# A change to a kernel

A Trainium2 kernel in raw Bass for eight cores. Each change is traced through the code before it is run; then its result is given, and at the end why.

## The inputs

From the reference program:

~~~python
kernel_name = 'mk_sandwich_d1_jaxref_4096_1839da'
def setup_inputs(seed: int = 0):
    np.random.seed(seed)
    _w = jnp.asarray
    def _L0_attn_setup():
        import math
        import jax, jax.numpy as jnp
        import numpy as np
        NUM_HEADS = 32
        HIDDEN = 4096
        HEAD_DIM = HIDDEN // NUM_HEADS
        NEG_INF = -1e+30
        def _alibi_slopes(n: int) -> jnp.ndarray:
            cp2 = 2 ** math.floor(math.log2(n))
            base = 2.0 ** (-2.0 ** (-(math.log2(cp2) - 3)))
            slopes = base ** np.arange(1, cp2 + 1, dtype=np.float64)
            if cp2 != n:
                extra_base = 2.0 ** (-2.0 ** (-(math.log2(2 * cp2) - 3)))
                rem = min(cp2, n - cp2)
                extra = extra_base ** np.arange(1, 1 + 2 * rem, 2, dtype=np.float64)
                slopes = np.concatenate([slopes, extra])
            return jnp.asarray(slopes, dtype=jnp.float32)
        key = jax.random.key(seed)
        k1, k2, k3 = jax.random.split(key, 3)
        B, S = (2, 2048)
        hidden_states = jax.random.normal(k1, (B, S, HIDDEN), dtype=jnp.float32)
        Wqkv = jax.random.normal(k2, (HIDDEN, NUM_HEADS * HEAD_DIM + 2 * HEAD_DIM), dtype=jnp.float32) * 0.02
        Wo = jax.random.normal(k3, (HIDDEN, HIDDEN), dtype=jnp.float32) * 0.02
        return {'hidden_states': hidden_states, 'Wqkv': Wqkv, 'Wo': Wo}
    _L0_attn_in = _L0_attn_setup()
    def _L0_ffn_setup():
        import jax, jax.numpy as jnp
        import numpy as np
        import math
        D = 4096
        TOKENS = (4, 2048)
        P = 0.8
        def conn_dense(kernel, x):
            w = jnp.where(kernel, jnp.asarray(1.0, x.dtype), jnp.asarray(-1.0, x.dtype))
            return x @ w
        def ei_dense(x, kernel, scale, p):
            in_dim = x.shape[-1]
            ne = round(in_dim * p)
            x_exc = x[..., :ne]
            x_inh = x[..., ne:]
            xx = jnp.concatenate([x_exc, -p / (1.0 - p) * x_inh], axis=-1)
            return scale * conn_dense(kernel, xx)
        key = jax.random.key(seed)
        ks = jax.random.split(key, 4)
        x = jax.random.normal(ks[0], (*TOKENS, D), dtype=jnp.float32)
        k0 = jax.random.bernoulli(ks[1], 0.5, (D, D))
        k1 = jax.random.bernoulli(ks[2], 0.5, (D, D))
        k2 = jax.random.bernoulli(ks[3], 0.5, (D, D))
        s = jnp.asarray(1.0 / math.sqrt(D), dtype=jnp.float32)
        return {'x': x, 'k0': k0, 's0': s, 'k1': k1, 's1': s, 'k2': k2, 's2': s}
    _L0_ffn_in = _L0_ffn_setup()
    _d = {
        "L0_attn_hidden_states": _L0_attn_in["hidden_states"],
        "L0_attn_Wqkv": _L0_attn_in["Wqkv"],
        "L0_attn_Wo": _L0_attn_in["Wo"],
        "L0_ffn_k0": _L0_ffn_in["k0"],
        "L0_ffn_s0": _L0_ffn_in["s0"],
        "L0_ffn_k1": _L0_ffn_in["k1"],
        "L0_ffn_s1": _L0_ffn_in["s1"],
        "L0_ffn_k2": _L0_ffn_in["k2"],
        "L0_ffn_s2": _L0_ffn_in["s2"],
    }
    _x0 = _d["L0_attn_hidden_states"]
    _d["L0_attn_hidden_states"] = jax.random.normal(jax.random.fold_in(jax.random.key(seed), 1), (8, 2048, 4096), dtype=_x0.dtype)
    del _x0
    return _d
~~~

## The kernel

This version passes the check below. Parts that the changes do not touch are left out, as marked.

~~~python
import functools
import math
import contextlib
import numpy as np
import ml_dtypes
import concourse.bass as bass
import concourse.mybir as mybir
from concourse.bass_utils import run_bass_kernel_spmd
F32 = mybir.dt.float32
BF16 = mybir.dt.bfloat16
U8 = mybir.dt.uint8
AF = mybir.ActivationFunctionType
ALU = mybir.AluOpType
D = 4096
S = 2048
NH = 32
HD = 128
NE = 3277
TB = 512
NB = 4
EPS = 1e-5
SCALE = float(np.float32(HD ** -0.5))
NEG = -1e30
EI = -4.0
NS = 4
S0, S1 = 2, 3
PV0 = 4
VW = 132
T0 = 6
def _slopes():
    base = 2.0 ** (-2.0 ** (-(math.log2(32) - 3)))
    return [float(np.float32(base ** (h + 1))) for h in range(NH)]
SLOPES = _slopes()
def _tier(h):
    if h < 4:
        return 64
    if h < 8:
        return 128
    if h < 12:
        return 256
    return 512
def _subtiles(h, qq, kt):
    qs = max(0, kt * 128 - qq * 512)
    T = _tier(h)
    qg0 = qq * 512 + qs
    qg_end = (qq + 1) * 512
    subs = []
    q = qg0
    while q < qg_end:
        q_hi = min(qg_end, (q // T + 1) * T)
        subs.append((q - qg0, q_hi - q, kt * 128 - (q_hi - 1)))
        q = q_hi
    return qs, 512 - qs, subs
def _plan_ebias():
    cols = {}
    for h in range(NH):
        for qq in range(4):
            for kt in range(4 * qq + 4):
                for _, _, delta in _subtiles(h, qq, kt)[2]:
                    cols.setdefault((h, delta), len(cols))
    tab = np.zeros((128, max(1, len(cols))), dtype=np.float32)
    p = np.arange(128, dtype=np.float64)
    for (h, delta), c in cols.items():
        tab[:, c] = (SLOPES[h] * (p + delta)).astype(np.float32)
    return cols, tab
EB_COLS, EB_TAB = _plan_ebias()
ORDER = [("qkv", 0), ("wo", 0),
         ("qkv", 1), ("f1", 0), ("f2", 0), ("f3", 0), ("wo", 1),
         ("qkv", 2), ("f1", 1), ("f2", 1), ("f3", 1), ("wo", 2),
         ("qkv", 3), ("f1", 2), ("f2", 2), ("wo", 3), ("f3", 2),
         ("f1", 3), ("f2", 3), ("f3a", 3), ("f3b", 3)]
LN_AT = {("wo", 0): [(0, 1)], ("qkv", 1): [(1, 0)], ("wo", 1): [(0, 2)],
         ("qkv", 2): [(1, 1)], ("wo", 2): [(0, 3)], ("qkv", 3): [(1, 2)],
         ("f3", 2): [(1, 3)]}
LN2_AT = {("wo", 1): 0, ("wo", 2): 1, ("f1", 3): 2}
ATT_AT = {("f1", 0): 1, ("f1", 1): 2, ("f1", 2): 3}
QKV_ORDER = [32, 33] + list(range(32))
NTILES = {"qkv": 34, "wo": 32, "f1": 32, "f2": 32, "f3": 32, "f3a": 32, "f3b": 32}
LAYER = {"f1": 0, "f2": 1, "f3": 2, "f3a": 2, "f3b": 2}
ROWS = {"f3a": (0, 1), "f3b": (2, 3)}
def rows_of(stage):
    return ROWS.get(stage[0], (0, 1, 2, 3))
BASE, AFFB, EVAB, EVDB = {}, {}, {}, {}
_n = _a = _ea = _ed = 0
for _st in ORDER:
    BASE[_st], AFFB[_st], EVAB[_st], EVDB[_st] = _n, _a, _ea, _ed
    _n += NTILES[_st[0]]
    _a += 32 if _st[0] in LAYER else 0
    if _st[0] == "qkv":
        _ea += 34
    elif _st[0] not in ("f1", "f2"):
        _ea += 8 * len(rows_of(_st))
    _ed += 32 if _st[0] in ("f1", "f2") else 0
NT_ALL = _n
LNI = {(0, 0): 0}
# ... lines 96 to 98 left out
XUSE = []
# ... lines 100 to 104 left out
XI = {use: n for n, use in enumerate(XUSE)}
N1 = {use: n for n, use in enumerate([x for x in XUSE if x[0] == 1])}
N2 = {use: n for n, use in enumerate([x for x in XUSE if x[0] == 2])}
RQ = {}
for _tl in range(4):
    RQ["x", 0, 0, _tl] = len(RQ)
for _st in ORDER:
    if _st[0] == "qkv" and _st[1] > 0:
        RQ["y", _st[1] - 1] = len(RQ)
    if _st == ("f3", 2):
# ... lines 115 to 121 left out
RQ["f", 3, 1] = len(RQ)
def att_steps(i):
    return [(h, kt) for h in range(NH) for kt in range(4 * i + 4)]
def step_weight(i, h, kt):
    qs, wd, subs = _subtiles(h, i, kt)
    return max(wd + 140 * len(subs), 652)
@functools.lru_cache(None)
def att_due(i):
    steps, turn, move = {}, {}, {}
    n = len(att_steps(i))
    cost = [step_weight(i, h, kt) for h, kt in att_steps(i)] + [652, 652]
    for j in range(n + 2):
        if i == 0:
            at = 16 * (4 + j // 4) + 4 * (j % 4) + 1
        else:
            at = 1002 * sum(cost[:j]) // sum(cost)
        steps.setdefault((at // 16, at % 16), []).append(j)
        h = head_end(i, j - 2)
        if h is not None:
            m = at + 4
            while m % 16 not in (6, 7, 8, 9):
                m += 1
            turn.setdefault((m // 16, m % 16), []).append(h)
            move.setdefault((m // 16, m % 16 + 2), []).append(h)
    return steps, turn, move
def head_end(i, j):
    steps = att_steps(i)
    if 0 <= j < len(steps) and steps[j][1] == 4 * i + 3:
        return steps[j][0]
    return None
LATE0 = {123: (29, 0), 127: (30, 1), 130: (31, T0)}
NO_ATT = ({}, {}, {})
ATT_BASE = {}
_j = 0
for _i in range(4):
    ATT_BASE[_i] = _j
    _j += len(att_steps(_i))
def diag_count(i):
    return sum(NH * 4 for _ in range(i))
def t_slots(stage):
    if stage in LN2_AT:
        return [5 + 4 * tl for tl in range(4)], [3 + 4 * tl for tl in range(4)]
    if stage[0] == "qkv" and stage[1] > 1:
        return [9 + 6 * tl for tl in range(4)], [7 + 6 * tl for tl in range(4)]
    return [6 + 6 * tl for tl in range(4)], [4 + 6 * tl for tl in range(4)]
def build_program():
    nc = bass.Bass("TRN2", target_bir_lowering=False)
    x_h = nc.dram_tensor("x", [S, D], F32, kind="ExternalInput").ap()
    wq_h = nc.dram_tensor("wq", [34, 128, D], F32, kind="ExternalInput").ap()
    wo_h = nc.dram_tensor("wo", [32, 128, D], F32, kind="ExternalInput").ap()
    k_h = [nc.dram_tensor(f"k{n}", [32, 128, D], U8, kind="ExternalInput").ap()
           for n in range(3)]
    sv_h = nc.dram_tensor("svals", [1, 4], F32, kind="ExternalInput").ap()
    id_h = nc.dram_tensor("ident", [128, 128], BF16, kind="ExternalInput").ap()
    onr_h = nc.dram_tensor("onesrow", [1, 128], F32, kind="ExternalInput").ap()
    tri_h = nc.dram_tensor("tri", [128, 128], F32, kind="ExternalInput").ap()
    cs_h = nc.dram_tensor("cs", [128, 1], F32, kind="ExternalInput").ap()
    eb_h = nc.dram_tensor("ebias", [128, EB_TAB.shape[1]], F32,
                          kind="ExternalInput").ap()
    x1_h = nc.dram_tensor("x1sp", [S, D], F32, kind="Internal").ap()
    wqb_h = nc.dram_tensor("wqb", [34, 128, D], BF16, kind="Internal").ap()
    wob_h = nc.dram_tensor("wob", [32, 128, D], BF16, kind="Internal").ap()
    out_h = nc.dram_tensor("out", [S, D], F32, kind="ExternalOutput").ap()
    ctx = contextlib.ExitStack()
    def sbt(name, shape, dt):
        return ctx.enter_context(nc.sbuf_tensor(name, shape, dt))
    Xb = sbt("Xb", [128, 32 * TB], BF16)
    Qb = sbt("Qb", [128, 32 * TB], BF16)
    Ub = sbt("Ub", [128, 32 * TB], BF16)
    Vx = sbt("Vx", [128, 32 * TB], BF16)
    KT = sbt("KT", [128, S], BF16)
    Vb = sbt("Vb", [128, 16, VW], BF16)
    wst = sbt("wst", [128, NS, D], BF16)
    xf = sbt("xf", [128, D], F32)
    zn = sbt("zn", [128, D], BF16)
    PT = sbt("PT", [128, 4, TB], BF16)
    At = sbt("At", [128, 2, 4, 128], BF16)
    rc = sbt("rc", [128, 4], F32)
    eb = sbt("eb_sb", [128, EB_TAB.shape[1]], F32)
    idt = sbt("idt", [128, 128], BF16)
    onr = sbt("onr", [1, 128], F32)
    tri = sbt("tri_sb", [128, 128], F32)
    cs = sbt("cs_sb", [128, 1], F32)
    sv1 = sbt("sv1", [1, 4], F32)
    svec = sbt("svec", [128, 12], F32)
    cst = sbt("cst", [128, 2], F32)
    bnx = sbt("bnx", [128, 2, 8, 6], F32)
    mvx = sbt("mvx", [128, 2, 2], F32)
    lnx = sbt("lnx", [128, 2, 4], F32)
    rsx = sbt("rsx", [128, 2], F32)
    bny = sbt("bny", [128, 4, 8, 6], F32)
    mvy = sbt("mvy", [128, 4, 2], F32)
    rsy = sbt("rsy", [128, 4], F32)
    c1 = sbt("c1", [128, 4, 4], F32)
    bnf = sbt("bnf", [128, 4, 8, 6], F32)
    mvf = sbt("mvf", [128, 4, 2], F32)
    rsf = sbt("rsf", [128, 4], F32)
    cc = sbt("cc", [128, 4], F32)
    cm = sbt("cm", [128, 4], F32)
    pb = [ctx.enter_context(nc.psum_tensor(f"pb{n}", [128, 512], F32))
          for n in range(8)]
    pt = {n: pb[n].ap().bitcast(BF16).rearrange("p (c n) -> p c n", n=128)
          for n in (0, 1, T0, T0 + 1)}
    def sem(name):
        return ctx.enter_context(nc.semaphore(name))
    sCon = sem("sCon")
    sIni = sem("sIni")
    sSv = sem("sSv")
    sX0 = [sem(f"sX0_{n}") for n in range(4)]
    sX3 = [sem(f"sX3_{n}") for n in range(4)]
    sR3 = sem("sR3")
    sO3 = sem("sO3")
    sOUT3 = sem("sOUT3")
    sW = [sem(f"sW{n}") for n in range(NS)]
    sCvt = sem("sCvt")
    sAff = sem("sAff")
    sTile = sem("sTile")
    sEvA = sem("sEvA")
    sEvD = sem("sEvD")
    sST = sem("sST")
    sMSK = sem("sMSK")
    sEXP = sem("sEXP")
    sPV = sem("sPV")
    sNM = sem("sNM")
    sAT = sem("sAT")
    sATe = sem("sATe")
    sMv = sem("sMv")
    sRs = sem("sRs")
    sZN = sem("sZN")
    sTr = sem("sTr")
    sTev = sem("sTev")
    sXL = [sem("sXL0"), sem("sXL1")]
    sX1 = sem("sX1")
    sX1S = [sem("sX1S0"), sem("sX1S1")]
    sO2 = sem("sO2")
    sOUT = [sem("sOUT0"), sem("sOUT1")]
    def fm(buf, c):
        return buf[:, c * TB:(c + 1) * TB]
    def tm(buf, tl, lo, hi):
        return buf[:, tl * D + lo:tl * D + hi]
    def t_dst(buf, r, tl):
        return buf[:, :].rearrange("p (c n) -> p c n", n=TB)[
            :, r * 8:r * 8 + 8, tl * 128:(tl + 1) * 128]
    def rows32(lo, hi, tl):
        half = (lo, hi)[tl // 2].ap().bitcast(F32)
        return half[:, (tl % 2) * D:(tl % 2 + 1) * D]
    LN_DST = {0: Vx, 1: Xb}
    def ln_dst(kind, i):
        return Qb if (kind, i) == (1, 3) else LN_DST[kind]
    class Once:
        def __init__(self, e):
            self.e = e
            self.seen = {}
        def wait_ge(self, s, v):
            if v > self.seen.get(id(s), 0):
                self.seen[id(s)] = v
                self.e.wait_ge(s, v)
    with ctx:
        with nc.Block() as blk:
            @blk.gpsimd
            def _(gp):
                ncvt = nf = 0
                for stage in ORDER:
                    kind, i = stage
                    if stage == ("wo", 1):
                        gp.wait_ge(sCvt, 16 * 66)
                    for p in range(NTILES[kind]):
                        n = BASE[stage] + p
                        if kind == "qkv":
                            src = (wq_h if i < 2 else wqb_h)[QKV_ORDER[p]]
                        elif kind == "wo":
                            src = (wo_h if i < 1 else wob_h)[p]
                        else:
                            src = k_h[LAYER[kind]][p]
                        if n in (0, 2):
                            gp.wait_ge(sX0[n + 1], 32)
                        if n >= NS:
                            gp.wait_ge(sTile, n - NS + 1)
                        gp.dma_start(out=wst[:, n % NS, :], in_=src
                                     ).then_inc(sW[n % NS], 16)
                        if kind in LAYER and i == 0:
                            nf += 1
                            if ncvt < nf * 66 // 96:
                                if ncvt < 32:
                                    gp.dma_start(out=wob_h[ncvt], in_=wo_h[ncvt]
                                                 ).then_inc(sCvt, 16)
                                else:
                                    gp.dma_start(out=wqb_h[ncvt - 32],
                                                 in_=wq_h[ncvt - 32]
                                                 ).then_inc(sCvt, 16)
                                ncvt += 1
                gp.wait_ge(sOUT[0], 16 * len(N2))
                gp.wait_ge(sOUT[1], 16 * len(N2))
                gp.wait_ge(sOUT3, 16 * 8)
            @blk.sync
            def _(sy):
                for tl in range(4):
                    for hf in range(2):
                        sy.dma_start(out=rows32(Ub, Xb, tl)[:, hf * 2048:(hf + 1) * 2048],
                                     in_=x_h[tl * 128:(tl + 1) * 128,
                                             hf * 2048:(hf + 1) * 2048]
                                     ).then_inc(sX0[tl], 16)
                    if tl == 0:
                        for dst, src in ((idt[:], id_h), (onr[:], onr_h), (sv1[:], sv_h),
                                         (tri[:], tri_h), (cs[:], cs_h), (eb[:], eb_h)):
                            sy.dma_start(out=dst, in_=src).then_inc(sCon, 16)
                sy.wait_ge(sTile, 8)
                for u, use in enumerate(XUSE):
                    kind, i, tl = use
                    row = i * TB + tl * 128
                    src = x1_h if kind == 2 else x_h
                    for hf in range(2):
                        if u > 0:
                            pk, pi, ptl = XUSE[u - 1]
                            if pk < 2:
                                sy.wait_ge(sZN, 4 * LNI[pk, pi] + ptl + 1)
                            if pk == 1:
                                sy.wait_ge(sX1S[hf], 16 * (N1[XUSE[u - 1]] + 1))
                            if pk == 2:
                                sy.wait_ge(sOUT[hf], 16 * (N2[XUSE[u - 1]] + 1))
                        sy.dma_start(out=xf[:, hf * 2048:(hf + 1) * 2048],
                                     in_=src[row:row + 128,
                                             hf * 2048:(hf + 1) * 2048]
                                     ).then_inc(sXL[hf], 16)
                    for hf in range(2):
                        if kind == 1:
                            sy.wait_ge(sX1, 2 * N1[use] + hf + 1)
                            sy.dma_start(out=x1_h[row:row + 128,
                                                  hf * 2048:(hf + 1) * 2048],
                                         in_=xf[:, hf * 2048:(hf + 1) * 2048]
                                         ).then_inc(sX1S[hf], 16)
                        if kind == 2:
                            sy.wait_ge(sO2, 2 * N2[use] + hf + 1)
                            sy.dma_start(out=out_h[row:row + 128,
                                                   hf * 2048:(hf + 1) * 2048],
                                         in_=xf[:, hf * 2048:(hf + 1) * 2048]
                                         ).then_inc(sOUT[hf], 16)
                for tl in range(4):
                    sy.wait_ge(sTile, BASE[("f1", "f2")[tl // 2], 3] + 32)
                    for hf in range(2):
                        if tl == 0:
                            sy.wait_ge(sX1S[hf], 16 * len(N1))
                        row = 3 * TB + tl * 128
                        sy.dma_start(out=rows32(Qb, Ub, tl)[:, hf * 2048:(hf + 1) * 2048],
                                     in_=x1_h[row:row + 128, hf * 2048:(hf + 1) * 2048]
                                     ).then_inc(sX3[tl], 16)
                for tl in range(4):
                    for hf in range(2):
                        row = 3 * TB + tl * 128
                        sy.wait_ge(sO3, 2 * tl + hf + 1)
                        sy.dma_start(out=out_h[row:row + 128, hf * 2048:(hf + 1) * 2048],
                                     in_=rows32(Qb, Ub, tl)[:, hf * 2048:(hf + 1) * 2048]
                                     ).then_inc(sOUT3, 16)
            @blk.tensor
            def _(t):
                tw = Once(t)
                free = {}
                def bank(b):
                    if b in free:
                        tw.wait_ge(*free[b])
                    return pb[b]
                def weight(stage, p):
                    n = BASE[stage] + p
                    if stage[0] in LAYER:
                        tw.wait_ge(sAff, AFFB[stage] + p + 1)
                    else:
                        tw.wait_ge(sW[n % NS], 16 * (n // NS + 1))
                    return wst[:, n % NS, :]
                def pv(i, j):
                    h, kt = att_steps(i)[j]
                    qs, wd, _ = _subtiles(h, i, kt)
                    g = ATT_BASE[i] + j
                    hh = i * NH + h
                    tw.wait_ge(sEXP, g + 1)
                    for q in range(qs // 128, 4):
                        if kt == 0:
                            bank(PV0 + q)
                        m = t.matmul(pb[PV0 + q][:, 0:129],
                                     PT[:, g % 4, q * 128 - qs:q * 128 - qs + 128],
                                     Vb[:, kt, 0:129],
                                     start=(kt == 0), stop=(kt == 4 * i + q))
                        if kt == 4 * i + q:
                            free[PV0 + q] = (sNM, 4 * hh + q + 1)
                    m.then_inc(sPV, 1)
                def att_transpose(i, h, b):
                    hh = i * NH + h
                    tw.wait_ge(sNM, 4 * hh + 4)
                    bank(b)
                    for q in range(4):
                        m = t.transpose(pt[b][:, q, :], At[:, hh % 2, q, :], idt[:])
                    m.then_inc(sAT, 1)
                    free[b] = (sATe, hh + 1)
                def att(i, j):
                    if j >= 2:
                        pv(i, j - 2)
                    steps = att_steps(i)
                    if j >= len(steps):
                        return
                    h, kt = steps[j]
                    qs, wd, _ = _subtiles(h, i, kt)
                    g = ATT_BASE[i] + j
                    tw.wait_ge(sEvA, EVAB["qkv", i] + 2 + h + 1)
                    bank(S0 + g % 2)
                    t.matmul(pb[S0 + g % 2][:, 0:wd],
                             KT[:, kt * 128:(kt + 1) * 128],
# ... lines 427 to 429 left out
                def transposes(kind, i, tl, r):
                    L = 4 * LNI[kind, i] + tl
                    rows = tm(Qb, tl, 0, D) if L < 4 else zn[:, :]
                    tw.wait_ge(sZN, L + 1)
                    b = T0 + r % 2
                    bank(b)
                    for c in range(8):
                        m = t.transpose(pt[b][:, c, :],
                                        rows[:, (r * 8 + c) * 128:
                                             (r * 8 + c + 1) * 128], idt[:])
                    m.then_inc(sTr, 1)
                    free[b] = (sTev, 4 * L + r + 1)
                def beside(stage, p, r):
                    for kind, i in LN_AT.get(stage, []):
                        for tl, slot in enumerate(t_slots(stage)[0]):
                            if slot == p:
                                transposes(kind, i, tl, r)
                def first_kv(tl):
                    tw.wait_ge(sTev, 4 * tl + 4)
                    for p in range(2):
                        w = weight(("qkv", 0), p)
                        for c in range(32):
                            xs = Vx[:, c * TB + tl * 128:c * TB + tl * 128 + 128]
# ... lines 453 to 456 left out
                        if tl == 3:
                            m.then_inc(sTile, 1)
                            free[p] = (sEvA, p + 1)
                def feature_major(stage, src, due, ai, off, fo):
                    kind, i = stage
                    for p in range(2 if stage == ("qkv", 0) else 0, NTILES[kind]):
                        w = weight(stage, p)
                        b = (BASE[stage] + p) % 2
                        bank(b)
                        if fo == 33 and p == 1:
                            for tl in range(4):
                                for c in range(32):
                                    m = t.matmul(
                                        pb[b][:, tl * 128:(tl + 1) * 128],
                                        src[:, c * TB + tl * 128:
                                            c * TB + tl * 128 + 128],
                                        w[:, c * 128:(c + 1) * 128],
# ... lines 474 to 476 left out
                        else:
                            for c in range(32):
                                if kind == "f2" and p == 0 and c >= 29:
                                    tw.wait_ge(sEvD, EVDB["f1", i] + c + 1)
                                m = t.matmul(pb[b][:, :],
                                             w[:, c * 128:(c + 1) * 128],
                                             fm(src, c),
                                             start=(c == 0), stop=(c == 31))
                                if c == 31:
# ... lines 486 to 488 left out
                                if c % 2 == 1:
                                    for j in due[0].get((off + p, c // 2), []):
                                        att(ai, j)
                                    for h in due[1].get((off + p, c // 2), []):
                                        att_transpose(ai, h, 1 - b)
                        if kind == "qkv":
                            free[b] = (sEvA, EVAB[stage] + p + 1)
                        else:
                            free[b] = (sEvD, EVDB[stage] + p + 1)
                def token_major(stage, src):
                    kind, i = stage
                    rows = rows_of(stage)
                    for s in range(8):
                        for g in range(4):
# ... lines 503 to 509 left out
                            for ri, tl in enumerate(rows):
# ... lines 511 to 513 left out
                                for ii in range(8):
                                    c = g * 8 + ii
                                    m = t.matmul(
                                        pb[b][:, :],
                                        src[:, c * TB + tl * 128:
                                            c * TB + tl * 128 + 128],
                                        w[:, ii * 512:(ii + 1) * 512],
# ... lines 521 to 525 left out
                                beside(stage, p, tl)
                            if stage == ("wo", 0) and p == 0:
                                att_transpose(0, *LATE0[130])
                t.wait_ge(sCon, 6 * 16)
# ... lines 530 to 539 left out
                for stage in ORDER:
                    kind, i = stage
                    if kind == "qkv":
                        tw.wait_ge(sTev, 16 * (LNI[0, i] + 1))
                        feature_major(stage, Vx, att_due(0) if i == 0 else NO_ATT, 0, 0, 33)
# ... lines 545 to 561 left out
            def _(v):
# ... lines 563 to 566 left out
                v.memset(Vb[:, :, 128:129], 1.0)
                def affine_to(kidx):
                    while done["aff"] < kidx:
                        a = done["aff"]
                        st = [x for x in ORDER if x[0] in LAYER
                              and AFFB[x] <= a < AFFB[x] + 32][0]
                        n = BASE[st] + a - AFFB[st]
                        vw.wait_ge(sW[n % NS], 16 * (n // NS + 1))
                        v.tensor_scalar(wst[:, n % NS, :], wst[:, n % NS, :],
                                        2.0, -1.0, ALU.mult, ALU.add
                                        ).then_inc(sAff, 1)
                        done["aff"] = a + 1
                def row_stats(use):
                    kind, i, tl = use
                    L = 4 * LNI[kind, i] + tl
                    rows = rows32(Ub, Xb, tl) if L < 4 else xf
                    for j in range(8):
                        v.bn_stats(bnx[:, L % 2, j, :], rows[:, j * 512:(j + 1) * 512])
                    v.drain()
                    v.bn_aggr(mvx[:, L % 2, :],
                              bnx[:, L % 2, :, :].rearrange("p a b -> p (a b)")
                              ).then_inc(sMv, 1)
                def normalise(use):
                    kind, i, tl = use
                    L = 4 * LNI[kind, i] + tl
                    vw.wait_ge(sRs, RQ["x", kind, i, tl] + 1)
                    rows, dst = xf[:, :], zn[:, :]
                    if L < 4:
                        rows, dst = rows32(Ub, Xb, tl), tm(Qb, tl, 0, D)
                    else:
                        vw.wait_ge(sTr, 4 * L)
                    v.tensor_scalar(dst, rows, mvx[:, L % 2, 0:1],
                                    rsx[:, L % 2:L % 2 + 1],
                                    ALU.subtract, ALU.mult).then_inc(sZN, 1)
                def ln0(i):
                    for tl in range(4):
                        use = (0, i, tl)
                        vw.wait_ge(sXL[0], 16 * (XI[use] + 1))
                        vw.wait_ge(sXL[1], 16 * (XI[use] + 1))
                        row_stats(use)
                        yield
                        normalise(use)
                        yield
# ... lines 610 to 628 left out
                def final_constants(key, i, lo, hi):
                    vw.wait_ge(sRs, RQ[key] + 1)
                    v.scalar_tensor_tensor(cm[:, lo:hi], mvf[:, lo:hi, 0], -1.0,
                                           rsf[:, lo:hi], ALU.mult, ALU.mult)
                    v.drain()
                    v.tensor_tensor(cc[:, lo:hi], cm[:, lo:hi], c1[:, i, lo:hi], ALU.add)
                    v.drain()
                def last_residual(rows):
                    final_constants(("f", 3, rows[0] // 2), 3, rows[0], rows[-1] + 1)
                    for tl in rows:
                        vw.wait_ge(sX3[tl], 32)
                        for hf in range(2):
                            lo, hi = hf * 2048, (hf + 1) * 2048
                            x1 = rows32(Qb, Ub, tl)[:, lo:hi]
                            v.scalar_tensor_tensor(x1, tm(Xb, tl, lo, hi),
                                                   rsf[:, tl:tl + 1], x1,
                                                   ALU.mult, ALU.add).then_inc(sR3, 1)
                            yield
                def ln2(i):
                    final_constants(("f", i), i, 0, 4)
                    for tl in range(4):
                        for hf in range(2):
                            vw.wait_ge(sXL[hf], 16 * (XI[2, i, tl] + 1))
                            lo, hi = hf * 2048, (hf + 1) * 2048
                            v.scalar_tensor_tensor(
                                xf[:, lo:hi], tm(Xb, tl, lo, hi),
                                rsf[:, tl:tl + 1], xf[:, lo:hi],
                                ALU.mult, ALU.add)
                            v.drain()
                            v.tensor_scalar(xf[:, lo:hi], xf[:, lo:hi],
                                            cc[:, tl:tl + 1], None, ALU.add
                                            ).then_inc(sO2, 1)
                            yield
                def att_mask(i, j):
                    steps = att_steps(i)
                    if j < len(steps):
                        h, kt = steps[j]
                        g = ATT_BASE[i] + j
                        if kt >= 4 * i:
                            vw.wait_ge(sST, g + 1)
                            v.tensor_tensor(pb[S0 + g % 2][:, 0:128],
                                            pb[S0 + g % 2][:, 0:128],
                                            tri[:], ALU.add).then_inc(sMSK, 1)
                    if j >= 2:
                        h, kt = steps[j - 2]
                        q = kt - 4 * i
                        hh = i * NH + h
                        if q == 0 and hh >= 2:
                            vw.wait_ge(sAT, hh - 1)
                        if q >= 0:
                            vw.wait_ge(sPV, ATT_BASE[i] + j - 1)
                            v.reciprocal(rc[:, q:q + 1], pb[PV0 + q][:, 128:129])
                            v.drain()
                            v.tensor_scalar(At[:, hh % 2, q, :], pb[PV0 + q][:, 0:128],
                                            rc[:, q:q + 1], None, ALU.mult
                                            ).then_inc(sNM, 1)
                def att_move(i, h, b):
                    vw.wait_ge(sAT, i * NH + h + 1)
                    v.tensor_scalar(fm(Qb, h).rearrange("p (q n) -> p q n", n=128),
                                    pt[b][:, 0:4, :], 1.0, None, ALU.mult
                                    ).then_inc(sATe, 1)
                def hidden(stage, dst, p):
                    vw.wait_ge(sTile, BASE[stage] + p + 1)
                    layer = ("f1", "f2").index(stage[0])
                    ps = pb[(BASE[stage] + p) % 2]
                    if p < 26:
                        m = v.tensor_scalar(fm(dst, p), ps[:, :],
                                            svec[:, 4 + layer:5 + layer], 0.0,
                                            ALU.mult, ALU.max)
                        if p == 25:
                            v.drain()
                            m = v.tensor_scalar(fm(dst, p), fm(dst, p), cs[:, 0:1],
                                                None, ALU.mult)
                    else:
                        m = v.tensor_scalar(fm(dst, p), ps[:, :],
                                            svec[:, 7 + layer:8 + layer], 0.0,
                                            ALU.mult, ALU.min)
                    m.then_inc(sEvD, 1)
                def slice_stats(stage, s, src, st):
                    rows = rows_of(stage)
                    for ri, tl in enumerate(rows):
                        vw.wait_ge(sEvA, EVAB[stage] + len(rows) * s + ri + 1)
                        v.bn_stats(st[:, tl, s, :], tm(src, tl, s * 512, (s + 1) * 512))
                def whole_stats(st, mv, rows):
                    v.drain()
                    for tl in rows:
                        m = v.bn_aggr(mv[:, tl, :],
                                      st[:, tl, :, :].rearrange("p a b -> p (a b)"))
                    m.then_inc(sMv, 1)
                for tl in range(5):
                    if tl < 4:
                        vw.wait_ge(sX0[tl], 32)
                        row_stats((0, 0, tl))
                    if tl > 0:
                        normalise((0, 0, tl - 1))
                vw.wait_ge(sIni, 1)
                v.tensor_scalar(svec[:, 0:4], pb[S0][:, 0:4], 1.0, None, ALU.mult
                                ).then_inc(sSv, 1)
                v.drain()
                v.tensor_scalar(svec[:, 4:6], svec[:, 0:2], 2.0, None, ALU.mult)
                v.tensor_scalar(svec[:, 6:7], svec[:, 2:3], 1.0, None, ALU.mult)
                v.tensor_scalar(svec[:, 7:9], svec[:, 0:2], 2.0 * EI, None, ALU.mult)
                due, ai = NO_ATT, None
                for stage in ORDER:
                    kind, i = stage
                    if kind == "qkv":
                        if i == 0:
                            due = att_due(0)
                            for p in range(34):
                                for e in range(16):
                                    for j in due[0].get((p, e), []):
                                        att_mask(0, j)
                                    for h in due[2].get((p, e), []):
                                        att_move(0, h, 1 - (BASE[stage] + p) % 2)
                            for j in range(120, 131):
                                if j < 130:
                                    att_mask(0, j)
                                if j in LATE0:
                                    att_move(0, *LATE0[j])
                        else:
                            for side in rest + [ln1(i - 1)]:
                                for _ in side:
                                    pass
                    elif kind in ("f1", "f2"):
                        if kind == "f1":
                            ai = ATT_AT.get(stage)
                            due = att_due(ai) if ai else NO_ATT
                        side = ln2(LN2_AT[stage]) if stage in LN2_AT else iter(())
                        off = 0 if kind == "f1" else 32
                        ahead = 32 if stage == ("f2", 2) else 34
                        dst = Ub if kind == "f1" else Vx
                        affine_to(AFFB[stage] + 2)
                        for p in range(32):
                            affine_to(AFFB[stage] + min(p + 3, ahead))
                            for e in range(16):
                                for j in due[0].get((off + p, e), []):
                                    att_mask(ai, j)
                                for h in due[2].get((off + p, e), []):
                                    att_move(ai, h, 1 - (BASE[stage] + p) % 2)
                            hidden(stage, dst, p)
                            if p >= 2 and p % 3 == 0:
                                next(side, None)
                        for _ in side:
                            pass
                    else:
                        src, st, mv = (Ub, bny, mvy) if kind == "wo" else (Xb, bnf, mvf)
                        sides = [ln0(li) if k == 0 else ln1(li)
                                 for k, li in LN_AT.get(stage, [])]
                        if stage in LN2_AT:
                            sides.append(ln2(LN2_AT[stage]))
                        if kind == "f3b":
                            sides.append(last_residual((0, 1)))
                        if kind != "wo":
                            affine_to(AFFB[stage] + 2)
                        ahead = {"f3a": 64}.get(kind, 32)
                        for s in range(8):
                            for g in range(4):
                                if kind != "wo":
                                    affine_to(AFFB[stage] + min(4 * s + g + 3, ahead))
                                if g == 1 and s > 0:
                                    slice_stats(stage, s - 1, src, st)
                                p = 4 * s + g
                                if kind == "f3" and not (
                                        p < 24 and p % 6 in (2, 3, 5)):
                                    continue
                                if kind == "f3b" and p % 4:
                                    continue
                                for side in sides:
                                    if next(side, 1) is None:
                                        break
                        if kind == "wo":
                            rest = sides
                        else:
                            for side in sides:
                                for _ in side:
                                    pass
                        slice_stats(stage, 7, src, st)
                        whole_stats(st, mv, rows_of(stage))
                for _ in last_residual((2, 3)):
                    pass
            @blk.scalar
            def _(s):
                sw = Once(s)
                def rstd(key, var, dst):
                    sw.wait_ge(sMv, RQ[key] + 1)
                    n = {"x": 1}.get(key[0], 4) if len(key) != 3 else 2
                    lx = lnx[:, RQ[key] % 2, 0:n]
                    s.activation(lx, var, AF.Ln, bias=cst[:, 0:1])
                    s.drain()
                    s.activation(dst, lx, AF.Exp, scale=cst[:, 1:2]
                                 ).then_inc(sRs, 1)
                def rstd_row(kind, i, tl):
                    L = 4 * LNI[kind, i] + tl
                    rstd(("x", kind, i, tl), mvx[:, L % 2, 1:2],
                         rsx[:, L % 2:L % 2 + 1])
                def t_evac(kind, i, tl):
                    L = 4 * LNI[kind, i] + tl
                    for r in range(4):
                        sw.wait_ge(sTr, 4 * L + r + 1)
                        s.activation(t_dst(ln_dst(kind, i), r, tl),
                                     pt[T0 + r % 2][:, :, :], AF.Identity
                                     ).then_inc(sTev, 1)
                def beside(stage, p):
                    for kind, i in LN_AT.get(stage, []):
                        slots, rows = t_slots(stage)
                        for tl in range(4):
                            if slots[tl] == p:
                                t_evac(kind, i, tl)
                            if rows[tl] == p:
                                rstd_row(kind, i, tl)
                def add_constant(u):
                    sw.wait_ge(sR3, u + 1)
                    x1 = rows32(Qb, Ub, u // 2)[:, u % 2 * 2048:(u % 2 + 1) * 2048]
                    s.activation(x1, x1, AF.Identity, bias=cc[:, u // 2:u // 2 + 1]
                                 ).then_inc(sO3, 1)
                def exps(i, j):
                    h, kt = att_steps(i)[j]
                    qs, wd, subs = _subtiles(h, i, kt)
                    g = ATT_BASE[i] + j
                    sw.wait_ge(sST, g + 1)
                    if kt >= 4 * i:
                        sw.wait_ge(sMSK, diag_count(i) + 4 * h + kt - 4 * i + 1)
                    sw.wait_ge(sPV, g - 3)
                    for off, w, delta in subs:
                        col = EB_COLS[h, delta]
                        m = s.activation(PT[:, g % 4, off:off + w],
                                         pb[S0 + g % 2][:, off:off + w],
                                         AF.Exp, bias=eb[:, col:col + 1], scale=SCALE)
                    m.then_inc(sEXP, 1)
                for tl in range(5):
                    if tl < 4:
                        rstd_row(0, 0, tl)
                    if tl > 0:
                        t_evac(0, 0, tl - 1)
                due, ai = NO_ATT, None
                for stage in ORDER:
                    kind, i = stage
                    if kind == "qkv":
                        due = att_due(0) if i == 0 else NO_ATT
                        for p in range(34):
                            for e in range(16):
                                for j in due[0].get((p, e), []):
                                    exps(0, j)
                            beside(stage, p)
                            sw.wait_ge(sTile, BASE[stage] + p + 1)
                            ps = pb[(BASE[stage] + p) % 2]
                            if p == 0:
                                m = s.activation(KT[:, i * TB:(i + 1) * TB],
                                                 ps[:, :], AF.Identity)
                            elif p == 1:
                                m = s.activation(
# ... lines 880 to 884 left out
                            m.then_inc(sEvA, 1)
                            if i > 0 and p == (3 if i > 1 else 0):
                                rstd(("y", i - 1), mvy[:, :, 1], rsy[:, :])
                        if i == 0:
# ... lines 889 to 902 left out
                    else:
                        dst = Ub if kind == "wo" else Xb
                        rows = rows_of(stage)
                        for sl in range(8):
                            for g in range(4):
                                p = 4 * sl + g
                                beside(stage, p)
                                if g == 3:
                                    sw.wait_ge(sTile, BASE[stage] + p + 1)
                                    for ri, tl in enumerate(rows):
# ... lines 913 to 922 left out
                                        m.then_inc(sEvA, 1)
                                if p == 0 and stage in LN2_AT:
                                    rstd(("f", LN2_AT[stage]), mvf[:, :, 1], rsf[:, :])
                                if p == 0 and kind == "f3b":
                                    rstd(("f", 3, 0), mvf[:, 0:2, 1], rsf[:, 0:2])
                                if kind == "f3b" and p in (8, 12, 16, 20):
                                    add_constant((p - 8) // 4)
                                if p == 0 and stage == ("f3", 2):
                                    rstd(("y", 3), mvy[:, :, 1], rsy[:, :])
                rstd(("f", 3, 1), mvf[:, 2:4, 1], rsf[:, 2:4])
# ... lines 933 to 935 left out
def _consts():
    ident = np.eye(128, dtype=ml_dtypes.bfloat16)
    onesrow = np.ones((1, 128), dtype=np.float32)
    pp = np.arange(128)
    tri = np.where(pp[:, None] > pp[None, :], np.float32(NEG),
                   np.float32(0.0)).astype(np.float32)
    cs = np.where(25 * 128 + pp[:, None] < NE, np.float32(1.0),
                  np.float32(EI)).astype(np.float32)
    return ident, onesrow, tri, cs
def _by_features(w):
    nf = w.shape[1] // 128
    return np.ascontiguousarray(
        w.reshape(32, 128, nf, 128).transpose(2, 1, 0, 3)).reshape(nf, 128, D)
def _by_slices(w):
    return np.ascontiguousarray(
        w.reshape(4, 8, 128, 8, 512).transpose(3, 0, 2, 1, 4)).reshape(32, 128, D)
# ... lines 952 to 973 left out
~~~

## The check

Each version is built for the chip and then run in the instruction-level simulator with its race detector on. The run must end, and the outputs must be finite and agree with the reference within bounds. A version can fail by a data race, a semaphore race, a deadlock, NaN or inf, wrong values, a read of memory that it has not written, or a refusal by the build. The simulator fills memory that was never written with NaN and refuses most reads of bytes that still belong to an earlier tile.

## Change 1, to the kernel above

~~~diff
--- before.py
+++ after.py
@@ -284,11 +284,13 @@
                 for stage in ORDER:
                     kind, i = stage
                     if stage == ("wo", 1):
+                        gp.wait_ge(sCvt, 16 * 32)
+                    if stage == ("qkv", 3):
                         gp.wait_ge(sCvt, 16 * 66)
                     for p in range(NTILES[kind]):
                         n = BASE[stage] + p
                         if kind == "qkv":
-                            src = (wq_h if i < 2 else wqb_h)[QKV_ORDER[p]]
+                            src = (wq_h if i < 3 else wqb_h)[QKV_ORDER[p]]
                         elif kind == "wo":
                             src = (wo_h if i < 1 else wob_h)[p]
                         else:
@@ -299,9 +301,9 @@
                             gp.wait_ge(sTile, n - NS + 1)
                         gp.dma_start(out=wst[:, n % NS, :], in_=src
                                      ).then_inc(sW[n % NS], 16)
-                        if kind in LAYER and i == 0:
+                        if kind in LAYER and i < 2:
                             nf += 1
-                            if ncvt < nf * 66 // 96:
+                            if ncvt < nf * 66 // 190:
                                 if ncvt < 32:
                                     gp.dma_start(out=wob_h[ncvt], in_=wo_h[ncvt]
                                                  ).then_inc(sCvt, 16)
@@ -759,8 +761,9 @@
                         dst = Ub if kind == "f1" else Vx
                         affine_to(AFFB[stage] + 2)
                         for p in range(32):
-                            affine_to(AFFB[stage] + min(p + 3, ahead))
                             for e in range(16):
+                                if e == 9:
+                                    affine_to(AFFB[stage] + min(p + 3, ahead))
                                 for j in due[0].get((off + p, e), []):
                                     att_mask(ai, j)
                                 for h in due[2].get((off + p, e), []):
~~~

### Trace

1. The hunks, in the diff's order.
- Pool, stage ("wo", 1): the wait on `sCvt` falls from 16\*66 to 16\*32. The wait for 16\*66 moves to ("qkv", 3).
- Pool, `src`: ("qkv", 2) now reads fp32 `wq_h`. Only ("qkv", 3) reads `wqb_h`.
- Pool, conversion pacing: LAYER stages with i < 2 take part, and the rate is `nf * 66 // 190`. This touches `wob_h`, `wqb_h` and `sCvt`.
- Vector, f1/f2 stages: `affine_to(... min(p + 3, ahead))` moves from before the e loop to e == 9. This touches `wst`, `sW` and `sAff`.

2. Conversion totals. The stages are f1, f2, f3 for i = 0 and 1, so nf runs to 192. First trips: nf=1 and nf=2 give 0, and nf=3 gives 198//190 = 1, so `wob_h[0]` is issued. At nf=190 the quotient is 66. At nf=192 it is 12672//190 = 66. The quotient never rises by more than one per trip, so `ncvt` ends at 66 and the last index is 65-32 = 33, inside the 34 tiles of `wqb`. No access is out of bounds, and 16\*66 is reachable.

3. Is 16\*32 reachable at ("wo", 1)? By ORDER, the stages f1, f2, f3 of i = 0 lie before it, so nf = 96 and 96\*66//190 = 6336//190 = 33. The 32nd conversion (`wob_h[31]`) goes out at nf=93 (6138//190 = 32). The 33rd needs nf\*66 >= 6270, so it goes out at nf=95 (6270//190 = 33). Thus 33 DMAs are issued, worth up to 528, and the wait for 512 cannot starve.

4. Does 512 then mean that the 32 `wob` conversions have landed? The 33rd, `wqb_h[0]`, also carries `.then_inc(sCvt, 16)` and is issued at f3 p=30, before the wait. Between nf=93 and the wait the Pool queue waits only on `sTile`, for slot reuse; nothing waits on `sCvt`. The Trainium skill's DMA page states that each of the 16 engines posts its own +1, that a shared semaphore can have its count filled by a later DMA's early engines, and that two DMAs on one queue are not ordered in completion. So 512 can be made of, say, 31 full conversions, 8 from `wob_h[31]` and 8 from `wqb_h[0]`. Different increments can meet this wait. The old wait used 1056 with exactly 66 issued, so every increment was needed.

5. What follows from it: ("wo", 1) loads `wob_h[p]` from DRAM right after the wait. The wait alone then does not order the write of `wob_h[31]`, or of an earlier one, ahead of its read. The read of tile 31 comes much later in time and is held back by `sTile`. The wait itself is met first.

6. The second wait, at ("qkv", 3): ORDER places it after ("f3", 1) and ("wo", 2), so all 66 are issued and 1056 is exact. `wqb_h` is read only there. ("wo", 2) and ("wo", 3) read `wob_h`; ("wo", 2) precedes the full wait.

7. Is the new source of ("qkv", 2) legal? `wq_h` is fp32 and `wst` is bf16, so the DMA casts. It goes out on `gp.dma_start`, the software path, which the skill allows to cast. ("qkv", 0) and ("qkv", 1) have the same shape, [128, 4096]. The bf16 result is the same conversion. This place is sound.

8. Can the moved affine deadlock? At stage start `affine_to(AFFB + 2)` covers tiles 0 and 1. In trip p=0 at e=9 it converts tile 2, at p=15 tile 17, and at p=31 with `ahead` 34 the next stage's tile 1. PE at tile p needs `sAff` AFFB+p+1, issued in trip p-2 at e=9 (or at stage start), so every mask that Vector waits for inside trip p, even at e < 9, comes from a PE tile already supplied. The affine of tile p+2 waits for its load, which needs `sTile` >= n-3, that is, tile p-2 complete; PE finishes that before tile p, and `hidden` has already waited for tile p-1. No cycle appears.

9. Is `hidden` or `bank` disturbed? `hidden(stage, dst, p)` still follows the e loop, and e == 9 occurs once per trip since e spans 0..15. The affine's only operand is `wst` in place, guarded by `sW`. With `ahead` 32 at ("f2", 2), p=29 to 31 stop at 32, as the min requires. The omitted lines of `att` and `feature_major` are not needed for this.

10. Weighing. The Vector move, the counts and the cast source hold. The fault is the wait for 16\*32 with 33 conversions outstanding on one semaphore: the surplus increment exists in every issue order, since it precedes the wait in the same queue. It would be met as a semaphore race at ("wo", 1). The remaining doubt is whether the detector treats same-queue completions as ordered. The forecast is a semaphore race.

Verdict before the run: it fails with a semaphore race (chance of passing: 10 in 100).

### Result

The version failed with a semaphore race.

~~~text
SemaphoreRace: Pool (I-469) waits for semaphore $118 sCvt >= 512, which can be met by Pool (I-461) (incremented it to 512) and also by Pool (I-466) (incremented it to 528): on hardware the wait may pass after either.
~~~

## Trying a fix

Step 4 of the trace found it: Pool I-469 is the `16 * 32` wait for 512, I-461 the 32nd conversion, and I-466 the surplus 33rd that takes `sCvt` to 528. The wait must count all 33 conversions issued before it; the 1056 wait already counts all 66.

~~~diff
--- before.py
+++ after.py
@@ -285,5 +285,5 @@
                     kind, i = stage
                     if stage == ("wo", 1):
-                        gp.wait_ge(sCvt, 16 * 32)
+                        gp.wait_ge(sCvt, 16 * 33)
                     if stage == ("qkv", 3):
                         gp.wait_ge(sCvt, 16 * 66)
~~~

Exactly 33 conversions precede ("wo", 1), so 528 needs every increment, and all 32 tiles of `wob_h` have landed before their loads. The 34th is issued after the wait, hence ordered behind it, and 1056 stays exact. The count is reachable: 96 * 66 // 190 is 33. The remaining risk is a second fault hidden behind the first, in the moved `affine_to` or the casting loads of ("qkv", 2); neither shows one by count. Chance of passing: 92 in 100.

The patched version passed the check.

The run confirms that a wait for all 33 conversions ends the report and bares no second fault; the patched version was not run on a chip. The patch cures the fault and keeps every hunk of the change. ("wo", 1) now also waits for `wqb_h[0]`, which it does not read. The 33 is tied to the 190 in the pacing and must follow it. The code shows no other place to mend, as the wait at ("qkv", 3) is exact.

## Why change 1 failed

The deciding rule is in the Trainium skill's DMA page: DMAs on one queue need not complete in order, and on a shared semaphore a later DMA's engine increments can fill an earlier one's count. Before the change the wait needed every increment issued, so none was surplus. By the skill page a chip could also pass the failing wait before every `wob_h` write lands. Not run.

The trace in hindsight. The forecast was right, and step 4 decided it. The result settles step 10's doubt for this wait: the detector does not take the increments of these two DMAs of one Pool queue on `sCvt` as ordered. The patched version's wait passes only when all 32 `wob_h` writes have landed, `wqb_h[0]` with them. Steps 7 to 9 clear the cast source and the moved `affine_to`. The patched version keeps both and passed the check, though no run tested either alone. Step 9 sets the left-out lines aside, and the verdict did not rest on them.

To carry over. When a wait on a DMA semaphore is for a partial count, count the increments on that semaphore that are not ordered after the wait. If there are more than the wait needs, each surplus one must be ordered after the completion of those that the wait counts. Otherwise the wait does not name the transfers it is meant to cover.
